# A change to a kernel

A Trainium2 kernel in raw Bass. Each change is traced through the code before it is run; then its result is given, and at the end why.

## The inputs

From the reference program:

~~~python
kernel_name = 'mk_dlrm_tower_d1_rec_r8_8f63c8'
~~~

The reference program's inputs, by name, type and shape:

~~~text
r_dense_features: float32 [2048, 128]
ids: int32 [2048, 26]
tbl_0: float32 [1250, 128]
tbl_1: float32 [1000, 128]
tbl_2: float32 [1250, 128]
tbl_3: float32 [12500, 128]
tbl_4: float32 [1250, 128]
tbl_5: float32 [1000, 128]
tbl_6: float32 [125000, 128]
tbl_7: float32 [1000, 128]
tbl_8: float32 [1250, 128]
tbl_9: float32 [1000, 128]
tbl_10: float32 [12500, 128]
tbl_11: float32 [1250, 128]
tbl_12: float32 [1250, 128]
tbl_13: float32 [1250, 128]
tbl_14: float32 [1250, 128]
tbl_15: float32 [1250, 128]
tbl_16: float32 [1250, 128]
tbl_17: float32 [1000, 128]
tbl_18: float32 [1250, 128]
tbl_19: float32 [1250, 128]
tbl_20: float32 [1000, 128]
tbl_21: float32 [1250, 128]
tbl_22: float32 [1000, 128]
tbl_23: float32 [12500, 128]
tbl_24: float32 [1000, 128]
tbl_25: float32 [1000, 128]
W_top1: float32 [607, 512]
b_top1: float32 [512]
W_top2: float32 [512, 256]
b_top2: float32 [256]
W_top3: float32 [256, 1]
~~~

## The kernel

This version passes the check below.

~~~python
from contextlib import ExitStack
import numpy as np
import concourse.bass as bass
from concourse import mybir
F32, F32R, I32 = mybir.dt.float32, mybir.dt.float32r, mybir.dt.int32
ALU = mybir.AluOpType
P = 128
BATCH, D, FEATURES = 2048, 128, 26
TILES = BATCH // P
PER_BLOCK = 2
BLOCKS = TILES // PER_BLOCK
LAST = BLOCKS - 1
COLS = PER_BLOCK * P
VECTORS = FEATURES + 1
HALF = (VECTORS - 1) // 2
PAIRS = VECTORS * HALF
H1, H2 = 512, 256
LAYER1, LAYER2 = H1 // P, H2 // P
LAYERS = LAYER1 + LAYER2 + 1
FIRST_OUTS, LAST_OUTS = range(1), range(1, LAYER1)
PRODUCT_FEATURES = [1, 5, 7, 9, 17, 20, 22, 24]
ROW_FEATURES = [f for f in range(FEATURES) if f not in PRODUCT_FEATURES]
N_ROW, N_PRODUCT = len(ROW_FEATURES), len(PRODUCT_FEATURES)
SLOT_VECTORS = [0] + [f + 1 for f in ROW_FEATURES] + [f + 1 for f in PRODUCT_FEATURES]
PRODUCT_SLOT = 1 + N_ROW
TABLE_ROWS = 1000
CHUNKS = -(-TABLE_ROWS // P)
ROWS_K = TABLE_ROWS // CHUNKS
ROWS_SPRAY = ROWS_K - ROWS_K % 16
HOT = 3
HIGH, LOW = range(2)
SPREAD = 2
SPREADS = N_PRODUCT // SPREAD
SPREAD_PLACES = 2
PART_PAIRS = [(HIGH, HIGH), (HIGH, LOW), (LOW, HIGH)]
GROUPS = [list(range(a, min(a + 4, PRODUCT_SLOT))) for a in range(0, PRODUCT_SLOT, 4)]
N_GROUPS = len(GROUPS)
EVEN_GROUPS, ODD_GROUPS = (N_GROUPS + 1) // 2, N_GROUPS // 2
IN_QUAD = 4
QUADS = P // IN_QUAD
PER_BANK = 4
FILLS = QUADS // PER_BANK
DOT_BANKS = 3
SQUARE = IN_QUAD * VECTORS
WINDOW = 32
SHARE = 2
WRAPPED = VECTORS + HALF
WRAP_SPRAY = 16
F_PER_K = P // HALF
K_PAIRS = F_PER_K * HALF
K_TILES = 1 + PAIRS // K_PAIRS
SCRATCH_STORES = 2 * IN_QUAD
HIDDEN_LOADS = K_TILES - 1
WEIGHT_LOADS = 7
AGAIN_LOADS = 4
WEIGHT_SPLITS = 3
SPLIT_AFTER = 5
def pair_rows():
    at = {}
    for a in range(VECTORS):
        for b in range(a + 1, VECTORS):
            at[a, b] = D + len(at)
    rows = []
    for f in range(VECTORS):
        for k in range(1, HALF + 1):
            pair = SLOT_VECTORS[f], SLOT_VECTORS[(f + k) % VECTORS]
            rows.append(at[min(pair), max(pair)])
    return rows
def build(nc, dense, ids, ids_by_feature, tables, W1, b1, W2, b2, W3, y):
    with ExitStack() as ctx:
        def sb(name, shape, dt=F32):
            return ctx.enter_context(nc.sbuf_tensor(name, shape, dt))
        def sb_split(name, shape):
            with nc.sbuf_tensor("whole_" + name, shape, F32) as whole:
                pass
            low = sb("low_" + name, shape, F32R)
            return whole, [sb("high_" + name, shape, F32R), low]
        def sem(name):
            return ctx.enter_context(nc.semaphore(name))
        def bank(name):
            return ctx.enter_context(nc.psum_tensor(name, [P, 512], F32))
        all_ids = sb("all_ids", [P, TILES, FEATURES], I32)
        tile_ids = sb("tile_ids", [P, PER_BLOCK, FEATURES], I32)
        spread_ids = sb("spread_ids", [P, SPREAD_PLACES, SPREAD, COLS], I32)
        rows = sb("rows", [P, PER_BLOCK, PRODUCT_SLOT, D])
        whole_tables, parts = sb_split("tables", [P, N_PRODUCT, CHUNKS, D])
        with nc.sbuf_tensor("last_weights", [P, HOT * CHUNKS * COLS], F32) as last_weights:
            pass
        one_hot = sb("one_hot", [P, HOT, CHUNKS, COLS], F32R)
        chunk_row = sb("chunk_row", [P, CHUNKS])
        identity = sb("identity", [P, P])
        combined = sb("combined", [P, PER_BLOCK, P, WINDOW])
        ahead = sb("ahead", [P, N_PRODUCT, P])
        dots = sb("dots", [P, SHARE * VECTORS, PER_BLOCK * QUADS])
        whole0, hidden0 = sb_split("hidden0", [P, K_TILES, COLS])
        whole1, hidden1 = sb_split("hidden1", [P, LAYER1, COLS])
        hidden2 = sb("hidden2", [P, LAYER2, PER_BLOCK, P])
        whole_w1, w1 = sb_split("w1", [P, K_TILES, H1])
        whole_w2, w2 = sb_split("w2", [P, LAYER1, H2])
        w3 = sb("w3", [P, LAYER2])
        bias1 = sb("bias1", [P, LAYER1])
        bias2 = sb("bias2", [P, LAYER2])
        y_sb = sb("y_sb", [P, TILES])
        w1_again = whole1[:].rearrange("p k s -> p (k s)")[:, 0:H1]
        last_w1 = last_weights[:, 0:K_TILES * H1].rearrange("p (k n) -> p k n", k=K_TILES)
        last_w1_again = last_weights[:, K_TILES * H1:(K_TILES + 1) * H1]
        last_w2 = last_weights[:, (K_TILES + 1) * H1:(K_TILES + 1) * H1 + LAYER1 * H2].rearrange("p (k n) -> p k n", k=LAYER1)
        scratch = nc.dram_tensor("scratch", (WINDOW, WRAPPED, IN_QUAD, PER_BLOCK * QUADS), F32).ap()
        turned = [bank(f"turned{i}") for i in range(2)]
        looked_up = [bank(f"looked_up{i}") for i in range(2)]
        group_bank = [turned[0], turned[1], looked_up[0], looked_up[1], turned[0]]
        dot_bank = [bank("dot_bank0"), bank("dot_bank1"), turned[1]]
        mlp_bank = [bank(f"mlp_bank{i}") for i in range(2)]
        layer1_bank = mlp_bank + looked_up
        ids_loaded = sem("ids_loaded")
        spread_loaded = [sem(f"spread_loaded{i}") for i in range(SPREAD_PLACES)]
        weights_loaded = sem("weights_loaded")
        weights_folded = sem("weights_folded")
        weights_high = sem("weights_high")
        weights_split = sem("weights_split")
        last_weights_loaded = sem("last_weights_loaded")
        last_weights_folded = sem("last_weights_folded")
        zeros_cleared = sem("zeros_cleared")
        pairs_may_split = sem("pairs_may_split")
        pairs_high = sem("pairs_high")
        pairs_split = sem("pairs_split")
        hidden1_high = sem("hidden1_high")
        hidden1_split = sem("hidden1_split")
        dense_high = sem("dense_high")
        table_loaded = [sem(f"table_loaded{n}") for n in range(N_PRODUCT)]
        high_part_made = sem("high_part_made")
        table_split = sem("table_split")
        identity_cleared = sem("identity_cleared")
        constants_ready = sem("constants_ready")
        tile_may_start = sem("tile_may_start")
        ids_copied = sem("ids_copied")
        tile_ids_ready = sem("tile_ids_ready")
        gathered = [[sem(f"gathered{u}_{g}") for g in range(N_GROUPS)] for u in range(PER_BLOCK)]
        dense_loaded = [sem(f"dense_loaded{u}") for u in range(PER_BLOCK)]
        one_hot_ready = sem("one_hot_ready")
        product_done = sem("product_done")
        product_copied = sem("product_copied")
        ahead_moved = sem("ahead_moved")
        turned_done = sem("turned_done")
        even_copied = sem("even_copied")
        odd_copied = sem("odd_copied")
        dense_kept = sem("dense_kept")
        dots_done = sem("dots_done")
        dots_copied = sem("dots_copied")
        dots_may_change = sem("dots_may_change")
        scratch_stored = sem("scratch_stored")
        hidden_loaded = [sem(f"hidden_loaded{k}") for k in range(HIDDEN_LOADS)]
        scratch_left = sem("scratch_left")
        layer_done = sem("layer_done")
        layer_copied = sem("layer_copied")
        y_stored = sem("y_stored")
        block = ctx.enter_context(nc.Block())
        TURNS = PER_BLOCK * N_GROUPS
        DOT_FILLS = PER_BLOCK * FILLS
        ids_by_tile = ids.rearrange("(p t) f -> p t f", t=TILES)
        dense_by_tile = dense.rearrange("(p t) d -> p t d", t=TILES)
        def columns(ap, only):
            if only is None:
                return ap
            return ap.rearrange("k (j u i) -> k u j i", j=IN_QUAD, u=PER_BLOCK)[:, only]
        def vectors(u):
            return combined[:, u, :, 0:VECTORS]
        def tile_columns(ap, only):
            return ap[:, 0:COLS] if only is None else ap[:, 0:P]
        @block.sync
        def _(sp):
            def load_dense(m, u):
                sp.dma_start(rows[:, u, 0:1, :],
                             dense_by_tile[:, bass.ds(m * PER_BLOCK + u, 1), :]).then_inc(dense_loaded[u], 16)
            def load_spread_ids(m, q):
                i = q % SPREAD_PLACES
                sp.dma_start(spread_ids[:, i], ids_by_feature[bass.ds(m, 1), q * SPREAD:(q + 1) * SPREAD, :].rearrange(
                    "m f s -> m (f s)").to_broadcast([P, SPREAD * COLS]).rearrange(
                    "p (f s) -> p f s", f=SPREAD)).then_inc(spread_loaded[i], 16)
            def load_table(n):
                t = tables[PRODUCT_FEATURES[n]]
                t = t.rearrange("(p c) d -> p c d", c=CHUNKS)
                for a, b in ((0, ROWS_SPRAY), (ROWS_SPRAY, ROWS_K)):
                    sp.dma_start(whole_tables[a:b, n, :, :], t[a:b]).then_inc(table_loaded[n], 16)
            def load_weights(to_w1, to_again, to_w2, loaded):
                sp.dma_start(to_w1[:, 0, :], W1[0:D, :]).then_inc(loaded, 16)
                sp.dma_start(to_again, W1[D + PAIRS:D + PAIRS + D, :]).then_inc(loaded, 16)
                sp.dma_start(to_w1[0:K_PAIRS, 1:K_TILES, :],
                             W1[D:D + PAIRS, :].rearrange("(k p) n -> p k n", p=K_PAIRS)).then_inc(loaded, 16)
                sp.dma_start(to_w2, W2.rearrange("(k p) n -> p k n", p=P)).then_inc(loaded, 16)
            def next_spread_ids(m, spreads):
                for q in spreads:
                    sp.wait_ge(one_hot_ready, m * N_PRODUCT + (q - SPREAD_PLACES + 1) * SPREAD)
                    load_spread_ids(m + q // SPREADS, q % SPREADS)
            def next_dense(m, u):
                sp.wait_ge(turned_done, m * TURNS + (u + 1) * N_GROUPS)
                load_dense(m + 1, u)
            def through_scratch(n, fills, first, only):
                s = slice(0, PER_BLOCK * QUADS) if only is None else slice(only * QUADS, (only + 1) * QUADS)
                if not first:
                    for k in range(HIDDEN_LOADS):
                        sp.wait_ge(hidden_loaded[k], n * 16)
                        sp.sem_inc(scratch_left, 1)
                sp.wait_ge(dots_copied, fills)
                for j in range(IN_QUAD):
                    c = j % SHARE * VECTORS
                    sp.dma_start(scratch[:, 1:VECTORS, j, s],
                                 dots[WINDOW * j:WINDOW * (j + 1), c + 1:c + VECTORS, s]).then_inc(scratch_stored, 16)
                    r = VECTORS - WRAP_SPRAY
                    sp.dma_start(scratch[r:VECTORS, VECTORS:WRAPPED, j, s],
                                 dots[WINDOW * j + r:WINDOW * j + VECTORS, c:c + HALF, s]).then_inc(scratch_stored, 16)
                sp.wait_ge(scratch_stored, (n + 1) * SCRATCH_STORES * 16)
                if not first:
                    sp.wait_ge(layer_done, (n - 1) * LAYERS + LAYER1)
                for k in range(HIDDEN_LOADS):
                    step = WRAPPED + 1
                    at = step * F_PER_K * k + 1
                    own = scratch.rearrange("f g j s -> (f g) j s")[at:at + step * F_PER_K, :, s]
                    if only is None:
                        own = own.rearrange("(f k) j s -> f k (j s)", k=step)[:, 0:HALF]
                        sp.dma_start(whole0[0:K_PAIRS, 1 + k, :], own).then_inc(hidden_loaded[k], 16)
                    else:
                        to = whole0[0:K_PAIRS, 1 + k, :].rearrange("p (j u i) -> p j u i", j=IN_QUAD, u=PER_BLOCK)
                        own = own.rearrange("(f k) j s -> f k j s", k=step)[:, 0:HALF]
                        sp.dma_start(to[:, :, only, :], own).then_inc(hidden_loaded[k], 16)
            sp.dma_start(all_ids[:], ids_by_tile).then_inc(ids_loaded, 16)
            load_spread_ids(0, 0)
            load_table(0)
            load_spread_ids(0, 1)
            for n in range(1, HOT):
                load_table(n)
            load_dense(0, 0)
            next_spread_ids(0, range(SPREAD_PLACES, SPREAD_PLACES + 1))
            for n in range(HOT, N_PRODUCT):
                load_table(n)
            next_spread_ids(0, range(SPREAD_PLACES + 1, SPREADS + SPREAD_PLACES))
            load_dense(0, 1)
            load_weights(whole_w1, w1_again, whole_w2[:], weights_loaded)
            with nc.allow_non_contiguous_dma(reason="a few hundred words of biases, once"):
                sp.dma_start(w3[:], W3.rearrange("(k p) o -> p (k o)", p=P)).then_inc(weights_loaded, 16)
                sp.dma_start(bias1[:], b1.rearrange("(k p) -> p k", p=P)).then_inc(weights_loaded, 16)
                sp.dma_start(bias2[:], b2.rearrange("(k p) -> p k", p=P)).then_inc(weights_loaded, 16)
            def steady(m, first):
                next_dense(m, 0)
                next_spread_ids(m + 1, range(SPREAD_PLACES, SPREADS + SPREAD_PLACES))
                next_dense(m, 1)
                through_scratch(m, (m + 1) * DOT_FILLS, first, None)
            steady(0, True)
            with sp.Fori(1, BLOCKS - 2) as m:
                steady(m, False)
            next_dense(LAST - 1, 0)
            next_spread_ids(LAST, range(SPREAD_PLACES, SPREADS))
            sp.wait_ge(product_done, BLOCKS * N_PRODUCT)
            load_weights(last_w1, last_w1_again, last_w2, last_weights_loaded)
            next_dense(LAST - 1, 1)
            through_scratch(LAST - 1, LAST * DOT_FILLS, False, None)
            through_scratch(LAST, LAST * DOT_FILLS + FILLS, False, 0)
            through_scratch(LAST + 1, BLOCKS * DOT_FILLS, False, 1)
            sp.wait_ge(layer_copied, (BLOCKS + 1) * LAYERS)
            sp.dma_start(y.rearrange("(p t) o -> p (t o)", t=TILES), y_sb[:]).then_inc(y_stored, 16)
            sp.wait_ge(y_stored, 16)
        @block.gpsimd
        def _(pool):
            def gather_tile(m, u, first):
                if not first:
                    pool.wait_ge(turned_done, (m - 1) * TURNS + (u + 1) * N_GROUPS)
                    pool.sem_inc(tile_may_start, 1)
                nc.gpsimd.tensor_copy(tile_ids[:, u, :], all_ids[:, bass.ds(m * PER_BLOCK + u, 1), :].rearrange(
                    "p t f -> p (t f)")).then_inc(ids_copied, 1)
                pool.wait_ge(ids_copied, m * PER_BLOCK + u + 1)
                pool.sem_inc(tile_ids_ready, 1)
                for g, slots in enumerate(GROUPS):
                    for slot in slots:
                        if slot == 0:
                            continue
                        f = ROW_FEATURES[slot - 1]
                        nc.gpsimd.indirect_dma_start(
                            rows[:, u, slot, :], None, tables[f][:, :],
                            bass.IndirectOffsetOnAxis(ap=tile_ids[:, u, f:f + 1], axis=0)).then_inc(gathered[u][g], 16)
            nc.gpsimd.memset(identity[:], 0.0).then_inc(identity_cleared, 1)
            nc.gpsimd.memset(combined[:, :, :, VECTORS:], 0.0).then_inc(zeros_cleared, 1)
            nc.gpsimd.iota(chunk_row[:], pattern=[[1, CHUNKS]], base=0, channel_multiplier=CHUNKS,
                           allow_small_or_imprecise_dtypes=True).then_inc(constants_ready, 1)
            pool.wait_ge(identity_cleared, 1)
            nc.gpsimd.affine_select(out=identity[:], in_=identity[:], compare_op=ALU.not_equal, fill=1.0, base=0,
                                    pattern=[[-1, P]], channel_multiplier=1).then_inc(constants_ready, 1)
            pool.wait_ge(ids_loaded, 16)
            for u in range(PER_BLOCK):
                gather_tile(0, u, True)
            with pool.Fori(1, BLOCKS) as m:
                for u in range(PER_BLOCK):
                    gather_tile(m, u, False)
        @block.tensor
        def _(pe):
            def look_up_products(m, first):
                for n in range(N_PRODUCT):
                    pe.wait_ge(one_hot_ready, m * N_PRODUCT + n + 1)
                    if first:
                        pe.wait_ge(table_split, n + 1)
                    if n >= 2:
                        pe.wait_ge(product_copied, m * N_PRODUCT + n - 1)
                    for part in (HIGH, LOW):
                        for c in range(CHUNKS):
                            last = nc.tensor.matmul(looked_up[n % 2][:, 0:COLS], parts[part][0:ROWS_K, n, c, :],
                                                    one_hot[0:ROWS_K, n % HOT, c, :],
                                                    start=(part == HIGH and c == 0),
                                                    stop=(part == LOW and c == CHUNKS - 1))
                    last.then_inc(product_done, 1)
            def turn_tile(m, u, products, first=False):
                if not first:
                    pe.wait_ge(dots_copied, (m * PER_BLOCK + u) * FILLS)
                pe.wait_ge(dense_loaded[u], (m + 1) * 16)
                for g, slots in enumerate(GROUPS):
                    if g == 2:
                        pe.wait_ge(product_copied, products)
                    pe.wait_ge(gathered[u][g], (m + 1) * 16 * (len(slots) - (g == 0)))
                    if g == 4:
                        pe.wait_ge(even_copied, (m * PER_BLOCK + u) * EVEN_GROUPS + 1)
                    for q, slot in enumerate(slots):
                        last = nc.tensor.transpose(group_bank[g][:, q * P:(q + 1) * P], rows[:, u, slot, :], identity[:])
                    last.then_inc(turned_done, 1)
            def dot_tile(m, u):
                pe.wait_ge(even_copied, (m * PER_BLOCK + u + 1) * EVEN_GROUPS)
                pe.wait_ge(odd_copied, (m * PER_BLOCK + u + 1) * ODD_GROUPS)
                if u == 0:
                    pe.wait_ge(product_copied, (m + 1) * N_PRODUCT)
                else:
                    pe.wait_ge(ahead_moved, m + 1)
                for b in range(FILLS):
                    if b >= DOT_BANKS:
                        pe.wait_ge(dots_copied, m * DOT_FILLS + u * FILLS + b - DOT_BANKS + 1)
                    for q in range(PER_BANK):
                        at = (b * PER_BANK + q) * IN_QUAD
                        last = nc.tensor.matmul(dot_bank[b % DOT_BANKS][:, q * SQUARE:(q + 1) * SQUARE],
                                                combined[:, u, at:at + IN_QUAD, :].rearrange("d j s -> d (j s)"),
                                                vectors(u)[:, at:at + IN_QUAD, :], start=True, stop=True)
                    last.then_inc(dots_done, 1)
            def layer1(n, first, outs=range(LAYER1)):
                pe.wait_ge(dense_kept, n + 1)
                pe.wait_ge(pairs_split, n + 1)
                if first:
                    pe.wait_ge(weights_split, WEIGHT_SPLITS)
                for o in outs:
                    if not first or o >= 2:
                        pe.wait_ge(layer_copied, n * LAYERS + max(0, o - 1))
                    for k in range(K_TILES):
                        rows_k = P if k == 0 else K_PAIRS
                        for w, x in PART_PAIRS:
                            last = nc.tensor.matmul(mlp_bank[o % 2][:, 0:COLS], w1[w][0:rows_k, k, o * P:(o + 1) * P],
                                                    hidden0[x][0:rows_k, k, :], start=(k == 0 and w == x),
                                                    stop=(k == K_TILES - 1 and w == LOW))
                    last.then_inc(layer_done, 1)
            def layer1_of_tile(n, only):
                pe.wait_ge(last_weights_loaded, AGAIN_LOADS * 16)
                pe.wait_ge(last_weights_folded, 1)
                pe.wait_ge(dense_kept, BLOCKS)
                pe.wait_ge(layer_copied, n * LAYERS)
                for k in range(K_TILES):
                    if k > 0:
                        pe.wait_ge(hidden_loaded[k - 1], (n + 1) * 16)
                    rows_k = P if k == 0 else K_PAIRS
                    for o in range(LAYER1):
                        last = nc.tensor.matmul(layer1_bank[o][:, 0:P].rearrange("h (j i) -> h j i", j=IN_QUAD),
                                                last_w1[0:rows_k, k, o * P:(o + 1) * P],
                                                columns(whole0[0:rows_k, k, :], only),
                                                start=(k == 0), stop=(k == K_TILES - 1))
                        if k == K_TILES - 1:
                            last.then_inc(layer_done, 1)
            def layer2(n):
                pe.wait_ge(hidden1_split, n + 1)
                for o in range(LAYER2):
                    for k in range(LAYER1):
                        for w, x in PART_PAIRS:
                            last = nc.tensor.matmul(mlp_bank[o % 2][:, 0:COLS], w2[w][:, k, o * P:(o + 1) * P],
                                                    hidden1[x][:, k, :], start=(k == 0 and w == x),
                                                    stop=(k == LAYER1 - 1 and w == LOW))
                    last.then_inc(layer_done, 1)
            def layer2_of_tile(n):
                for o in range(LAYER2):
                    for k in range(LAYER1):
                        if o == 0:
                            pe.wait_ge(layer_copied, n * LAYERS + k + 1)
                        last = nc.tensor.matmul(mlp_bank[o % 2][:, 0:P], last_w2[:, k, o * P:(o + 1) * P],
                                                whole1[:, k, 0:P], start=(k == 0), stop=(k == LAYER1 - 1))
                    last.then_inc(layer_done, 1)
            def layer3(n, only=None):
                pe.wait_ge(layer_copied, n * LAYERS + LAYER1 + LAYER2)
                for u in (range(PER_BLOCK) if only is None else [only]):
                    for k in range(LAYER2):
                        last = nc.tensor.matmul(mlp_bank[0][:, u:u + 1], hidden2[:, k, u, :], w3[:, k:k + 1],
                                                start=(k == 0), stop=(k == LAYER2 - 1))
                last.then_inc(layer_done, 1)
            pe.wait_ge(zeros_cleared, 1)
            look_up_products(0, True)
            turn_tile(0, 0, N_PRODUCT, True)
            dot_tile(0, 0)
            turn_tile(0, 1, N_PRODUCT)
            dot_tile(0, 1)
            look_up_products(1, False)
            def steady(m, first):
                turn_tile(m, 0, (m + 1) * N_PRODUCT)
                if not first:
                    layer2(m - 2)
                dot_tile(m, 0)
                if not first:
                    layer3(m - 2)
                look_up_products(m + 1, False)
                turn_tile(m, 1, (m + 2) * N_PRODUCT)
                layer1(m - 1, first, outs=FIRST_OUTS)
                dot_tile(m, 1)
                layer1(m - 1, first, outs=LAST_OUTS)
            steady(1, True)
            with pe.Fori(2, LAST) as m:
                steady(m, False)
            turn_tile(LAST, 0, BLOCKS * N_PRODUCT)
            layer2(LAST - 2)
            dot_tile(LAST, 0)
            layer3(LAST - 2)
            layer1(LAST - 1, False)
            turn_tile(LAST, 1, BLOCKS * N_PRODUCT)
            dot_tile(LAST, 1)
            layer2(LAST - 1)
            layer3(LAST - 1)
            for u in range(PER_BLOCK):
                layer1_of_tile(LAST + u, u)
                layer2_of_tile(LAST + u)
                layer3(LAST + u, u)
        def group_views(u, g):
            slots = GROUPS[g]
            n = len(slots)
            return (vectors(u)[:, :, slots[0]:slots[0] + n],
                    group_bank[g][:, 0:n * P].rearrange("d (s p) -> d p s", s=n))
        @block.scalar
        def _(act):
            def copy_products(m, features=range(N_PRODUCT)):
                for n in features:
                    act.wait_ge(product_done, m * N_PRODUCT + n + 1)
                    nc.scalar.copy(vectors(0)[:, :, PRODUCT_SLOT + n], looked_up[n % 2][:, 0:P])
                    nc.scalar.copy(ahead[:, n, :], looked_up[n % 2][:, P:COLS]).then_inc(product_copied, 1)
            def move_ahead(m, products):
                act.wait_ge(product_copied, products)
                act.sem_inc(dots_may_change, 1)
                nc.scalar.copy(vectors(1)[:, :, PRODUCT_SLOT:VECTORS],
                               ahead[:].rearrange("d n p -> d p n")).then_inc(ahead_moved, 1)
            def copy_turned(m, u):
                for g in range(1, N_GROUPS, 2):
                    act.wait_ge(turned_done, m * TURNS + u * N_GROUPS + g + 1)
                    to, of = group_views(u, g)
                    nc.scalar.copy(to, of).then_inc(odd_copied, 1)
            def copy_dots(m, u, first):
                if u == 0 and not first:
                    act.wait_ge(scratch_stored, m * SCRATCH_STORES * 16)
                    act.sem_inc(dots_may_change, 1)
                for b in range(FILLS):
                    act.wait_ge(dots_done, m * DOT_FILLS + u * FILLS + b + 1)
                    at = u * QUADS + b * PER_BANK
                    for h in range(IN_QUAD // SHARE):
                        r, c = h * SHARE * WINDOW, h * SHARE * VECTORS
                        last = nc.scalar.copy(dots[r:r + SHARE * WINDOW, :, at:at + PER_BANK],
                                              dot_bank[b % DOT_BANKS][r:r + SHARE * WINDOW, 0:PER_BANK * SQUARE].rearrange(
                                                  "p (q c) -> p c q", q=PER_BANK)[:, c:c + SHARE * VECTORS, :])
                    last.then_inc(dots_copied, 1)
            def high_pairs(n):
                for k in range(HIDDEN_LOADS):
                    act.wait_ge(hidden_loaded[k], (n + 1) * 16)
                    act.sem_inc(pairs_may_split, 1)
                nc.scalar.copy(hidden0[HIGH][0:K_PAIRS, 1:K_TILES, :], whole0[0:K_PAIRS, 1:K_TILES, :]).then_inc(pairs_high, 1)
            def high_hidden1(n):
                act.wait_ge(layer_copied, n * LAYERS + LAYER1)
                nc.scalar.copy(hidden1[HIGH][:], whole1[:]).then_inc(hidden1_high, 1)
            for n in range(N_PRODUCT):
                act.wait_ge(table_loaded[n], 32)
                nc.scalar.copy(parts[HIGH][0:ROWS_K, n, :, :], whole_tables[0:ROWS_K, n, :, :]).then_inc(high_part_made, 1)
            copy_products(0)
            move_ahead(0, N_PRODUCT)
            copy_turned(0, 0)
            copy_dots(0, 0, True)
            copy_turned(0, 1)
            copy_dots(0, 1, True)
            copy_products(1)
            move_ahead(1, 2 * N_PRODUCT)
            act.wait_ge(weights_loaded, WEIGHT_LOADS * 16)
            nc.scalar.copy(w2[HIGH][:], whole_w2[:]).then_inc(weights_high, 1)
            nc.scalar.copy(w1[HIGH][0:K_PAIRS, 1:K_TILES, :], whole_w1[0:K_PAIRS, 1:K_TILES, :]).then_inc(weights_high, 1)
            act.wait_ge(weights_folded, 1)
            nc.scalar.copy(w1[HIGH][:, 0, :], whole_w1[:, 0, :]).then_inc(weights_high, 1)
            def steady(m):
                copy_turned(m, 0)
                copy_dots(m, 0, False)
                copy_products(m + 1, range(SPLIT_AFTER))
                high_pairs(m - 1)
                copy_products(m + 1, range(SPLIT_AFTER, N_PRODUCT))
                copy_turned(m, 1)
                copy_dots(m, 1, False)
                move_ahead(m + 1, (m + 2) * N_PRODUCT)
                high_hidden1(m - 1)
            with act.Fori(1, LAST) as m:
                steady(m)
            copy_turned(LAST, 0)
            copy_dots(LAST, 0, False)
            high_pairs(LAST - 1)
            copy_turned(LAST, 1)
            copy_dots(LAST, 1, False)
            high_hidden1(LAST - 1)
        @block.vector
        def _(dve):
            def make_low_part(n):
                dve.wait_ge(table_loaded[n], 32)
                dve.wait_ge(high_part_made, n + 1)
                nc.vector.tensor_tensor(parts[LOW][0:ROWS_K, n, :, :], whole_tables[0:ROWS_K, n, :, :],
                                        parts[HIGH][0:ROWS_K, n, :, :], ALU.subtract).then_inc(table_split, 1)
            def make_one_hots(m, n, first):
                q = n // SPREAD
                i = q % SPREAD_PLACES
                if n % SPREAD == 0:
                    dve.wait_ge(spread_loaded[i], (m * (SPREADS // SPREAD_PLACES) + q // SPREAD_PLACES + 1) * 16)
                if n >= HOT:
                    dve.wait_ge(product_done, m * N_PRODUCT + n - HOT + 1)
                elif not first:
                    dve.wait_ge(product_done, m * N_PRODUCT)
                for c in range(CHUNKS):
                    last = nc.vector.tensor_scalar(one_hot[:, n % HOT, c, :], spread_ids[:, i, n % SPREAD, :],
                                                   chunk_row[:, c:c + 1], None, ALU.is_equal)
                last.then_inc(one_hot_ready, 1)
            def copy_turned(m, u, first=False):
                if u == 0 and not first:
                    dve.wait_ge(dense_kept, m)
                for g in range(0, N_GROUPS, 2):
                    dve.wait_ge(turned_done, m * TURNS + u * N_GROUPS + g + 1)
                    to, of = group_views(u, g)
                    nc.vector.tensor_copy(to, of).then_inc(even_copied, 1)
            def keep_dense(m, first):
                dve.wait_ge(even_copied, (m * PER_BLOCK + 1) * EVEN_GROUPS + 1)
                if not first:
                    dve.wait_ge(layer_done, (m - 1) * LAYERS + LAYER1)
                if m is LAST:
                    for u in range(PER_BLOCK):
                        last = nc.vector.tensor_copy(columns(whole0[:, 0, :], u),
                                                     vectors(u)[:, :, 0].rearrange("d (i j) -> d j i", j=IN_QUAD))
                    last.then_inc(dense_kept, 1)
                    return
                for u in range(PER_BLOCK):
                    nc.vector.tensor_copy(columns(hidden0[HIGH][:, 0, :], u), vectors(u)[:, :, 0].rearrange(
                        "d (i j) -> d j i", j=IN_QUAD)).then_inc(dense_high, 1)
                dve.wait_ge(dense_high, (m + 1) * PER_BLOCK)
                for u in range(PER_BLOCK):
                    last = nc.vector.tensor_tensor(columns(hidden0[LOW][:, 0, :], u),
                                                   vectors(u)[:, :, 0].rearrange("d (i j) -> d j i", j=IN_QUAD),
                                                   columns(hidden0[HIGH][:, 0, :], u), ALU.subtract)
                last.then_inc(dense_kept, 1)
            def low_pairs(n):
                dve.wait_ge(pairs_high, n + 1)
                nc.vector.tensor_tensor(hidden0[LOW][0:K_PAIRS, 1:K_TILES, :], whole0[0:K_PAIRS, 1:K_TILES, :],
                                        hidden0[HIGH][0:K_PAIRS, 1:K_TILES, :], ALU.subtract).then_inc(pairs_split, 1)
            def low_hidden1(n):
                dve.wait_ge(hidden1_high, n + 1)
                nc.vector.tensor_tensor(hidden1[LOW][:], whole1[:], hidden1[HIGH][:], ALU.subtract).then_inc(hidden1_split, 1)
            def relu_layer1(n, only=None):
                for o in range(LAYER1):
                    dve.wait_ge(layer_done, n * LAYERS + o + 1)
                    of = mlp_bank[o % 2] if only is None else layer1_bank[o]
                    nc.vector.tensor_scalar(tile_columns(whole1[:, o, :], only), tile_columns(of, only),
                                            bias1[:, o:o + 1], 0.0, ALU.add, ALU.max).then_inc(layer_copied, 1)
            def relu_layer2(n, only=None):
                for o in range(LAYER2):
                    dve.wait_ge(layer_done, n * LAYERS + LAYER1 + o + 1)
                    of = tile_columns(mlp_bank[o % 2], only)
                    to = hidden2[:, o, :, :].rearrange("h u (i j) -> h j u i", j=IN_QUAD)
                    if only is None:
                        of = of.rearrange("h (j u i) -> h j u i", j=IN_QUAD, u=PER_BLOCK)
                    else:
                        of, to = of.rearrange("h (j i) -> h j i", j=IN_QUAD), to[:, :, only, :]
                    nc.vector.tensor_scalar(to, of, bias2[:, o:o + 1], 0.0, ALU.add, ALU.max).then_inc(layer_copied, 1)
            def copy_y(n, only=None):
                dve.wait_ge(layer_done, (n + 1) * LAYERS)
                if only is None:
                    to, of = y_sb[:, bass.ds(n * PER_BLOCK, PER_BLOCK)], mlp_bank[0][:, 0:PER_BLOCK]
                else:
                    t = LAST * PER_BLOCK + only
                    to, of = y_sb[:, t:t + 1], mlp_bank[0][:, only:only + 1]
                nc.vector.tensor_copy(to, of).then_inc(layer_copied, 1)
            dve.wait_ge(constants_ready, 2)
            for n in range(N_PRODUCT):
                make_one_hots(0, n, True)
                make_low_part(n)
            copy_turned(0, 0, True)
            for n in range(HOT):
                make_one_hots(1, n, False)
            copy_turned(0, 1)
            keep_dense(0, True)
            for n in range(HOT, N_PRODUCT):
                make_one_hots(1, n, False)
            dve.wait_ge(weights_loaded, WEIGHT_LOADS * 16)
            nc.vector.tensor_tensor(whole_w1[:, 0, :], whole_w1[:, 0, :], w1_again, ALU.add).then_inc(weights_folded, 1)
            dve.wait_ge(weights_high, WEIGHT_SPLITS)
            nc.vector.tensor_tensor(w2[LOW][:], whole_w2[:], w2[HIGH][:], ALU.subtract).then_inc(weights_split, 1)
            nc.vector.tensor_tensor(w1[LOW][0:K_PAIRS, 1:K_TILES, :], whole_w1[0:K_PAIRS, 1:K_TILES, :],
                                    w1[HIGH][0:K_PAIRS, 1:K_TILES, :], ALU.subtract).then_inc(weights_split, 1)
            nc.vector.tensor_tensor(w1[LOW][:, 0, :], whole_w1[:, 0, :], w1[HIGH][:, 0, :],
                                    ALU.subtract).then_inc(weights_split, 1)
            def steady(m, first):
                copy_turned(m, 0)
                if not first:
                    relu_layer2(m - 2)
                for n in range(HOT):
                    make_one_hots(m + 1, n, False)
                if not first:
                    copy_y(m - 2)
                for n in range(HOT, N_PRODUCT):
                    make_one_hots(m + 1, n, False)
                low_pairs(m - 1)
                copy_turned(m, 1)
                relu_layer1(m - 1)
                keep_dense(m, False)
                low_hidden1(m - 1)
            steady(1, True)
            with dve.Fori(2, LAST) as m:
                steady(m, False)
            copy_turned(LAST, 0)
            relu_layer2(LAST - 2)
            copy_y(LAST - 2)
            low_pairs(LAST - 1)
            dve.wait_ge(last_weights_loaded, AGAIN_LOADS * 16)
            nc.vector.tensor_tensor(last_w1[:, 0, :], last_w1[:, 0, :], last_w1_again, ALU.add).then_inc(last_weights_folded, 1)
            relu_layer1(LAST - 1)
            copy_turned(LAST, 1)
            keep_dense(LAST, False)
            low_hidden1(LAST - 1)
            relu_layer2(LAST - 1)
            copy_y(LAST - 1)
            for u in range(PER_BLOCK):
                relu_layer1(LAST + u, u)
                relu_layer2(LAST + u, u)
                copy_y(LAST + u, u)
_INS = (['r_dense_features', 'ids'] + [f'tbl_{i}' for i in range(FEATURES)]
        + ['W_top1', 'b_top1', 'W_top2', 'b_top2', 'W_top3'])
def kernel(**inputs):
    import concourse.bacc as bacc
    from concourse.bass_utils import run_bass_kernel_spmd as run
    nc = bacc.Bacc("TRN2", target_bir_lowering=False, num_devices=1)
    order = list(range(D)) + pair_rows() + list(range(D + PAIRS, D + PAIRS + D))
    arrays, args = {}, {}
    for name in _INS:
        a = np.asarray(inputs[name])
        if name == 'W_top1':
            a = a[np.array(order)]
        a = np.ascontiguousarray(a)
        arrays["in_" + name] = a
        args[name] = nc.dram_tensor("in_" + name, a.shape, mybir.dt.from_np(a.dtype), kind="ExternalInput").ap()
    a = np.asarray(inputs['ids'])[:, PRODUCT_FEATURES].reshape(P, BLOCKS, PER_BLOCK, N_PRODUCT)
    a = np.ascontiguousarray(a.transpose(1, 3, 2, 0).reshape(BLOCKS, N_PRODUCT, COLS))
    arrays["in_ids_by_feature"] = a
    by_feature = nc.dram_tensor("in_ids_by_feature", a.shape, mybir.dt.from_np(a.dtype), kind="ExternalInput").ap()
    y = nc.dram_tensor("out_y", (BATCH, 1), F32, kind="ExternalOutput").ap()
    build(nc, args['r_dense_features'], args['ids'], by_feature, [args[f'tbl_{i}'] for i in range(FEATURES)],
          args['W_top1'], args['b_top1'], args['W_top2'], args['b_top2'], args['W_top3'], y)
    return run(nc, [arrays], core_ids=[0]).results[0]["out_y"]
~~~

## The check

Each version is built for the chip and then run in the instruction-level simulator with its race detector on. The run must end, and the outputs must be finite and agree with the reference within bounds. A version can fail by a data race, a semaphore race, a deadlock, NaN or inf, wrong values, a read of memory that it has not written, or a refusal by the build. The simulator fills memory that was never written with NaN and refuses most reads of bytes that still belong to an earlier tile.

## Change 1, to the kernel above

~~~diff
--- before.py
+++ after.py
@@ -42,10 +42,10 @@
 FILLS = QUADS // PER_BANK
 DOT_BANKS = 3
 SQUARE = IN_QUAD * VECTORS
-WINDOW = 32
-SHARE = 2
 WRAPPED = VECTORS + HALF
+SPRAY = 32
 WRAP_SPRAY = 16
+MARGIN = SPRAY - VECTORS
 F_PER_K = P // HALF
 K_PAIRS = F_PER_K * HALF
 K_TILES = 1 + PAIRS // K_PAIRS
@@ -79,8 +79,8 @@
             return ctx.enter_context(nc.semaphore(name))
         def bank(name):
             return ctx.enter_context(nc.psum_tensor(name, [P, 512], F32))
-        all_ids = sb("all_ids", [P, TILES, FEATURES], I32)
-        tile_ids = sb("tile_ids", [P, PER_BLOCK, FEATURES], I32)
+        all_ids = sb("all_ids", [P, TILES, N_ROW], I32)
+        tile_ids = sb("tile_ids", [P, PER_BLOCK, N_ROW], I32)
         spread_ids = sb("spread_ids", [P, SPREAD_PLACES, SPREAD, COLS], I32)
         rows = sb("rows", [P, PER_BLOCK, PRODUCT_SLOT, D])
         whole_tables, parts = sb_split("tables", [P, N_PRODUCT, CHUNKS, D])
@@ -89,12 +89,25 @@
         one_hot = sb("one_hot", [P, HOT, CHUNKS, COLS], F32R)
         chunk_row = sb("chunk_row", [P, CHUNKS])
         identity = sb("identity", [P, P])
-        combined = sb("combined", [P, PER_BLOCK, P, WINDOW])
+        combined = sb("combined", [P, PER_BLOCK, P, VECTORS])
+        with nc.sbuf_tensor("high_hidden1", [P, LAYER1, COLS], F32R) as high_hidden1:
+            pass
         ahead = sb("ahead", [P, N_PRODUCT, P])
-        dots = sb("dots", [P, SHARE * VECTORS, PER_BLOCK * QUADS])
-        whole0, hidden0 = sb_split("hidden0", [P, K_TILES, COLS])
-        whole1, hidden1 = sb_split("hidden1", [P, LAYER1, COLS])
-        hidden2 = sb("hidden2", [P, LAYER2, PER_BLOCK, P])
+        dots = sb("dots", [P, SQUARE, PER_BLOCK * QUADS])
+        with nc.sbuf_tensor("whole_hidden0", [P, K_TILES, COLS], F32) as whole0:
+            pass
+        low_hidden0 = sb("low_hidden0", [P, K_TILES, COLS], F32R)
+        high_dense = sb("high_dense", [P, COLS], F32R)
+        with nc.sbuf_tensor("hidden2", [P, LAYER2, PER_BLOCK, P], F32) as hidden2:
+            pass
+        high_pairs = sb("high_pairs", [P, HIDDEN_LOADS, COLS], F32R)
+        def hidden0(part, rows_k, k):
+            if part == LOW:
+                return low_hidden0[0:rows_k, k, :]
+            return high_dense[:] if k == 0 else high_pairs[0:rows_k, k - 1, :]
+        with nc.sbuf_tensor("whole_hidden1", [P, LAYER1, COLS], F32) as whole1:
+            pass
+        hidden1 = [high_hidden1, sb("low_hidden1", [P, LAYER1, COLS], F32R)]
         whole_w1, w1 = sb_split("w1", [P, K_TILES, H1])
         whole_w2, w2 = sb_split("w2", [P, LAYER1, H2])
         w3 = sb("w3", [P, LAYER2])
@@ -105,7 +118,7 @@
         last_w1 = last_weights[:, 0:K_TILES * H1].rearrange("p (k n) -> p k n", k=K_TILES)
         last_w1_again = last_weights[:, K_TILES * H1:(K_TILES + 1) * H1]
         last_w2 = last_weights[:, (K_TILES + 1) * H1:(K_TILES + 1) * H1 + LAYER1 * H2].rearrange("p (k n) -> p k n", k=LAYER1)
-        scratch = nc.dram_tensor("scratch", (WINDOW, WRAPPED, IN_QUAD, PER_BLOCK * QUADS), F32).ap()
+        scratch = nc.dram_tensor("scratch", (MARGIN + SPRAY, WRAPPED, IN_QUAD, PER_BLOCK * QUADS), F32).ap()
         turned = [bank(f"turned{i}") for i in range(2)]
         looked_up = [bank(f"looked_up{i}") for i in range(2)]
         group_bank = [turned[0], turned[1], looked_up[0], looked_up[1], turned[0]]
@@ -120,10 +133,10 @@
         weights_split = sem("weights_split")
         last_weights_loaded = sem("last_weights_loaded")
         last_weights_folded = sem("last_weights_folded")
-        zeros_cleared = sem("zeros_cleared")
         pairs_may_split = sem("pairs_may_split")
         pairs_high = sem("pairs_high")
         pairs_split = sem("pairs_split")
+        hidden1_may_split = sem("hidden1_may_split")
         hidden1_high = sem("hidden1_high")
         hidden1_split = sem("hidden1_split")
         dense_high = sem("dense_high")
@@ -163,8 +176,6 @@
             if only is None:
                 return ap
             return ap.rearrange("k (j u i) -> k u j i", j=IN_QUAD, u=PER_BLOCK)[:, only]
-        def vectors(u):
-            return combined[:, u, :, 0:VECTORS]
         def tile_columns(ap, only):
             return ap[:, 0:COLS] if only is None else ap[:, 0:P]
         @block.sync
@@ -203,18 +214,19 @@
                         sp.sem_inc(scratch_left, 1)
                 sp.wait_ge(dots_copied, fills)
                 for j in range(IN_QUAD):
-                    c = j % SHARE * VECTORS
-                    sp.dma_start(scratch[:, 1:VECTORS, j, s],
-                                 dots[WINDOW * j:WINDOW * (j + 1), c + 1:c + VECTORS, s]).then_inc(scratch_stored, 16)
-                    r = VECTORS - WRAP_SPRAY
-                    sp.dma_start(scratch[r:VECTORS, VECTORS:WRAPPED, j, s],
-                                 dots[WINDOW * j + r:WINDOW * j + VECTORS, c:c + HALF, s]).then_inc(scratch_stored, 16)
+                    before = MARGIN if j == IN_QUAD - 1 else 0
+                    a, r, c = VECTORS * j - before, MARGIN - before, VECTORS * j
+                    sp.dma_start(scratch[r:r + SPRAY, 1:VECTORS, j, s],
+                                 dots[a:a + SPRAY, c + 1:c + VECTORS, s]).then_inc(scratch_stored, 16)
+                    a, r = VECTORS * (j + 1) - WRAP_SPRAY, MARGIN + VECTORS - WRAP_SPRAY
+                    sp.dma_start(scratch[r:r + WRAP_SPRAY, VECTORS:WRAPPED, j, s],
+                                 dots[a:a + WRAP_SPRAY, c:c + HALF, s]).then_inc(scratch_stored, 16)
                 sp.wait_ge(scratch_stored, (n + 1) * SCRATCH_STORES * 16)
                 if not first:
                     sp.wait_ge(layer_done, (n - 1) * LAYERS + LAYER1)
                 for k in range(HIDDEN_LOADS):
                     step = WRAPPED + 1
-                    at = step * F_PER_K * k + 1
+                    at = MARGIN * WRAPPED + step * F_PER_K * k + 1
                     own = scratch.rearrange("f g j s -> (f g) j s")[at:at + step * F_PER_K, :, s]
                     if only is None:
                         own = own.rearrange("(f k) j s -> f k (j s)", k=step)[:, 0:HALF]
@@ -276,9 +288,8 @@
                         f = ROW_FEATURES[slot - 1]
                         nc.gpsimd.indirect_dma_start(
                             rows[:, u, slot, :], None, tables[f][:, :],
-                            bass.IndirectOffsetOnAxis(ap=tile_ids[:, u, f:f + 1], axis=0)).then_inc(gathered[u][g], 16)
+                            bass.IndirectOffsetOnAxis(ap=tile_ids[:, u, slot - 1:slot], axis=0)).then_inc(gathered[u][g], 16)
             nc.gpsimd.memset(identity[:], 0.0).then_inc(identity_cleared, 1)
-            nc.gpsimd.memset(combined[:, :, :, VECTORS:], 0.0).then_inc(zeros_cleared, 1)
             nc.gpsimd.iota(chunk_row[:], pattern=[[1, CHUNKS]], base=0, channel_multiplier=CHUNKS,
                            allow_small_or_imprecise_dtypes=True).then_inc(constants_ready, 1)
             pool.wait_ge(identity_cleared, 1)
@@ -331,9 +342,9 @@
                         pe.wait_ge(dots_copied, m * DOT_FILLS + u * FILLS + b - DOT_BANKS + 1)
                     for q in range(PER_BANK):
                         at = (b * PER_BANK + q) * IN_QUAD
-                        last = nc.tensor.matmul(dot_bank[b % DOT_BANKS][:, q * SQUARE:(q + 1) * SQUARE],
-                                                combined[:, u, at:at + IN_QUAD, :].rearrange("d j s -> d (j s)"),
-                                                vectors(u)[:, at:at + IN_QUAD, :], start=True, stop=True)
+                        quad = combined[:, u, at:at + IN_QUAD, :].rearrange("d j s -> d (j s)")
+                        last = nc.tensor.matmul(dot_bank[b % DOT_BANKS][0:SQUARE, q * SQUARE:(q + 1) * SQUARE], quad, quad,
+                                                start=True, stop=True)
                     last.then_inc(dots_done, 1)
             def layer1(n, first, outs=range(LAYER1)):
                 pe.wait_ge(dense_kept, n + 1)
@@ -347,7 +358,7 @@
                         rows_k = P if k == 0 else K_PAIRS
                         for w, x in PART_PAIRS:
                             last = nc.tensor.matmul(mlp_bank[o % 2][:, 0:COLS], w1[w][0:rows_k, k, o * P:(o + 1) * P],
-                                                    hidden0[x][0:rows_k, k, :], start=(k == 0 and w == x),
+                                                    hidden0(x, rows_k, k), start=(k == 0 and w == x),
                                                     stop=(k == K_TILES - 1 and w == LOW))
                     last.then_inc(layer_done, 1)
             def layer1_of_tile(n, only):
@@ -390,7 +401,6 @@
                         last = nc.tensor.matmul(mlp_bank[0][:, u:u + 1], hidden2[:, k, u, :], w3[:, k:k + 1],
                                                 start=(k == 0), stop=(k == LAYER2 - 1))
                 last.then_inc(layer_done, 1)
-            pe.wait_ge(zeros_cleared, 1)
             look_up_products(0, True)
             turn_tile(0, 0, N_PRODUCT, True)
             dot_tile(0, 0)
@@ -428,19 +438,19 @@
         def group_views(u, g):
             slots = GROUPS[g]
             n = len(slots)
-            return (vectors(u)[:, :, slots[0]:slots[0] + n],
+            return (combined[:, u, :, slots[0]:slots[0] + n],
                     group_bank[g][:, 0:n * P].rearrange("d (s p) -> d p s", s=n))
         @block.scalar
         def _(act):
             def copy_products(m, features=range(N_PRODUCT)):
                 for n in features:
                     act.wait_ge(product_done, m * N_PRODUCT + n + 1)
-                    nc.scalar.copy(vectors(0)[:, :, PRODUCT_SLOT + n], looked_up[n % 2][:, 0:P])
+                    nc.scalar.copy(combined[:, 0, :, PRODUCT_SLOT + n], looked_up[n % 2][:, 0:P])
                     nc.scalar.copy(ahead[:, n, :], looked_up[n % 2][:, P:COLS]).then_inc(product_copied, 1)
             def move_ahead(m, products):
                 act.wait_ge(product_copied, products)
                 act.sem_inc(dots_may_change, 1)
-                nc.scalar.copy(vectors(1)[:, :, PRODUCT_SLOT:VECTORS],
+                nc.scalar.copy(combined[:, 1, :, PRODUCT_SLOT:VECTORS],
                                ahead[:].rearrange("d n p -> d p n")).then_inc(ahead_moved, 1)
             def copy_turned(m, u):
                 for g in range(1, N_GROUPS, 2):
@@ -454,18 +464,17 @@
                 for b in range(FILLS):
                     act.wait_ge(dots_done, m * DOT_FILLS + u * FILLS + b + 1)
                     at = u * QUADS + b * PER_BANK
-                    for h in range(IN_QUAD // SHARE):
-                        r, c = h * SHARE * WINDOW, h * SHARE * VECTORS
-                        last = nc.scalar.copy(dots[r:r + SHARE * WINDOW, :, at:at + PER_BANK],
-                                              dot_bank[b % DOT_BANKS][r:r + SHARE * WINDOW, 0:PER_BANK * SQUARE].rearrange(
-                                                  "p (q c) -> p c q", q=PER_BANK)[:, c:c + SHARE * VECTORS, :])
-                    last.then_inc(dots_copied, 1)
-            def high_pairs(n):
+                    nc.scalar.copy(dots[0:SQUARE, :, at:at + PER_BANK],
+                                   dot_bank[b % DOT_BANKS][0:SQUARE, 0:PER_BANK * SQUARE].rearrange(
+                                       "p (q c) -> p c q", q=PER_BANK)).then_inc(dots_copied, 1)
+            def split_pairs(n):
                 for k in range(HIDDEN_LOADS):
                     act.wait_ge(hidden_loaded[k], (n + 1) * 16)
                     act.sem_inc(pairs_may_split, 1)
-                nc.scalar.copy(hidden0[HIGH][0:K_PAIRS, 1:K_TILES, :], whole0[0:K_PAIRS, 1:K_TILES, :]).then_inc(pairs_high, 1)
-            def high_hidden1(n):
+                nc.scalar.copy(high_pairs[0:K_PAIRS], whole0[0:K_PAIRS, 1:K_TILES, :]).then_inc(pairs_high, 1)
+            def split_hidden1(n, moved):
+                act.wait_ge(ahead_moved, moved)
+                act.sem_inc(hidden1_may_split, 1)
                 act.wait_ge(layer_copied, n * LAYERS + LAYER1)
                 nc.scalar.copy(hidden1[HIGH][:], whole1[:]).then_inc(hidden1_high, 1)
             for n in range(N_PRODUCT):
@@ -488,20 +497,20 @@
                 copy_turned(m, 0)
                 copy_dots(m, 0, False)
                 copy_products(m + 1, range(SPLIT_AFTER))
-                high_pairs(m - 1)
+                split_pairs(m - 1)
                 copy_products(m + 1, range(SPLIT_AFTER, N_PRODUCT))
                 copy_turned(m, 1)
                 copy_dots(m, 1, False)
                 move_ahead(m + 1, (m + 2) * N_PRODUCT)
-                high_hidden1(m - 1)
+                split_hidden1(m - 1, m + 2)
             with act.Fori(1, LAST) as m:
                 steady(m)
             copy_turned(LAST, 0)
             copy_dots(LAST, 0, False)
-            high_pairs(LAST - 1)
+            split_pairs(LAST - 1)
             copy_turned(LAST, 1)
             copy_dots(LAST, 1, False)
-            high_hidden1(LAST - 1)
+            split_hidden1(LAST - 1, BLOCKS)
         @block.vector
         def _(dve):
             def make_low_part(n):
@@ -536,22 +545,22 @@
                 if m is LAST:
                     for u in range(PER_BLOCK):
                         last = nc.vector.tensor_copy(columns(whole0[:, 0, :], u),
-                                                     vectors(u)[:, :, 0].rearrange("d (i j) -> d j i", j=IN_QUAD))
+                                                     combined[:, u, :, 0].rearrange("d (i j) -> d j i", j=IN_QUAD))
                     last.then_inc(dense_kept, 1)
                     return
                 for u in range(PER_BLOCK):
-                    nc.vector.tensor_copy(columns(hidden0[HIGH][:, 0, :], u), vectors(u)[:, :, 0].rearrange(
+                    nc.vector.tensor_copy(columns(high_dense[:], u), combined[:, u, :, 0].rearrange(
                         "d (i j) -> d j i", j=IN_QUAD)).then_inc(dense_high, 1)
                 dve.wait_ge(dense_high, (m + 1) * PER_BLOCK)
                 for u in range(PER_BLOCK):
-                    last = nc.vector.tensor_tensor(columns(hidden0[LOW][:, 0, :], u),
-                                                   vectors(u)[:, :, 0].rearrange("d (i j) -> d j i", j=IN_QUAD),
-                                                   columns(hidden0[HIGH][:, 0, :], u), ALU.subtract)
+                    last = nc.vector.tensor_tensor(columns(low_hidden0[:, 0, :], u),
+                                                   combined[:, u, :, 0].rearrange("d (i j) -> d j i", j=IN_QUAD),
+                                                   columns(high_dense[:], u), ALU.subtract)
                 last.then_inc(dense_kept, 1)
             def low_pairs(n):
                 dve.wait_ge(pairs_high, n + 1)
-                nc.vector.tensor_tensor(hidden0[LOW][0:K_PAIRS, 1:K_TILES, :], whole0[0:K_PAIRS, 1:K_TILES, :],
-                                        hidden0[HIGH][0:K_PAIRS, 1:K_TILES, :], ALU.subtract).then_inc(pairs_split, 1)
+                nc.vector.tensor_tensor(low_hidden0[0:K_PAIRS, 1:K_TILES, :], whole0[0:K_PAIRS, 1:K_TILES, :],
+                                        high_pairs[0:K_PAIRS], ALU.subtract).then_inc(pairs_split, 1)
             def low_hidden1(n):
                 dve.wait_ge(hidden1_high, n + 1)
                 nc.vector.tensor_tensor(hidden1[LOW][:], whole1[:], hidden1[HIGH][:], ALU.subtract).then_inc(hidden1_split, 1)
@@ -644,6 +653,8 @@
         a = np.asarray(inputs[name])
         if name == 'W_top1':
             a = a[np.array(order)]
+        if name == 'ids':
+            a = a[:, ROW_FEATURES]
         a = np.ascontiguousarray(a)
         arrays["in_" + name] = a
         args[name] = nc.dram_tensor("in_" + name, a.shape, mybir.dt.from_np(a.dtype), kind="ExternalInput").ap()
~~~

### Trace

1. Hunks in order:
 - Constants: `WINDOW`, `SHARE` go; `SPRAY = 32`, `MARGIN = 5` come.
 - `all_ids`, `tile_ids` shrink to N_ROW = 18 columns.
 - `combined` rows go from 32 to 27 words. `high_hidden1` is allocated and released just before `ahead`. `dots` becomes 108 columns.
 - `whole0` is released before `low_hidden0`; `high_dense` is new; `hidden2` is released before `high_pairs`; `whole1` is released before `low_hidden1`.
 - `scratch` gets 37 rows; stores and the `at` offset change.
 - `zeros_cleared`, its memset and its wait go. `hidden1_may_split` comes.
 - Gather index is `slot - 1`. Dot matmuls use `quad` twice into `[0:SQUARE]`. Layer 1 uses `hidden0(...)`. `copy_dots` is one copy.
 - `split_pairs`, `split_hidden1(n, moved)` replace the old functions; DVE operands are renamed; host `ids` is cut.

2. Ids. Host: `a = a[:, ROW_FEATURES]`, so column s-1 is ROW_FEATURES[s-1], which matches `tables[f]` with `f = ROW_FEATURES[slot - 1]`. `in_ids_by_feature` still starts from `inputs['ids']`, uncut. Copy shapes are [P, 18] on both sides. Consistent.

3. Removed memset. Who now reads columns 27 to 31 of `combined`? They no longer exist: `quad` is 4*27 = 108 words. All 27 slots are written: 0 to 18 by `copy_turned`, 19 to 26 by `copy_products` (u=0) or `move_ahead` (u=1), and `dot_tile` waits on `even_copied`, `odd_copied` and either `product_copied` or `ahead_moved`. The wait and the increment of `zeros_cleared` left together. No hang.

4. Dot operands. lhsT is [128,108], rhs [128,108], output [0:108, q*108:(q+1)*108]. Four fill 432 of 512 words in one bank. Output starts at partition 0. The ScalarE copy reads [0:108, 432] as (108, 108, 4) into `dots[0:108, :, at:at+4]`, again from partition 0. Shapes agree.

5. Stores to `scratch`. j=0: a=0, r=5, dots[0:32] to rows 5..36. j=2: a=54, rows up to 85, inside 108. j=3: before=5, a=76, r=0: dots[76:108] to rows 0..31, so partition 81+f lands on row 5+f. Wrap: j=0 a=11, r=16, so f=11..26 on rows 16..31, columns 27..39; j=3 a=92..107. Every f has row 5+f. Loads: at = 200 + 369k + 1, step 41, so element f starts at (5+f)*40 + f+1 and takes 13. f=13 ends at column 26, without wrap; f=14 reaches 27, which the wrap covers; f=26 reads 27..39. The last slice ends at 200+1107+1 = 1308, under 1480. Column 0 and unwritten wrap rows are not among the 13. Values hold.

6. Aliases. K_TILES = 4, HIDDEN_LOADS = 3. `whole0`/`low_hidden0` are 4096 B each at one address; `whole1`/`low_hidden1` likewise, as in the former in-place split. New: `high_hidden1` (4*256*4 = 4096 B) covers `ahead` (8*128*4 = 4096 B). `hidden2` (2*2*128*4 = 2048 B) covers the first two thirds of `high_pairs` (3072 B). Space falls overall, so no sum is needed.

7. `ahead` against `high_hidden1`. Does the high part overwrite `ahead` too early? m=1: `split_hidden1(0, 3)` waits `ahead_moved` ≥ 3; moves of blocks 0, 1, 2 give 3. m=6: 8, after block 7. Final call: BLOCKS = 8, already reached. Other direction: `copy_products(m+1)` writes `ahead` while `layer2(m-2)` may read `high_hidden1`. ACT waits `product_done` of block m+1, which PE issues after `layer2(m-2)`; matmuls complete in program order. `low_hidden1(m-2)` is behind `hidden1_split`, which layer 2 awaited. The tail has no more `ahead` writes. Ordered.

8. `hidden2` against `high_pairs`, loop trips. Writers: DVE `relu_layer2(m-2)` and ACT `split_pairs(m-1)`; readers: PE `layer3(m-2)`, DVE `low_pairs(m-1)`, PE `layer1(m-1)`.
 - m=3: PE runs `layer2(1)`, `dot_tile(3,0)`, `layer3(1)`, `look_up_products(4)`. ACT runs `copy_products(4, range(5))`, whose last wait is product_done ≥ 4*8+5 = 37, issued after `layer3(1)`. Only then comes `split_pairs(2)`. Ordered by that wait.
 - The reverse: `relu_layer2(2)` in trip 4 waits layer_done ≥ 19, from `layer2(2)` after all of `layer1(2)`. Ordered.

9. The same pair in the tail, LAST = 7. ACT:
 `copy_turned(LAST, 0)`, `copy_dots(LAST, 0, False)`, `split_pairs(LAST - 1)`.
 No `copy_products` stands between. PE: `turn_tile(7,0)`, `layer2(5)`, `dot_tile(7,0)`, `layer3(5)`, `layer1(6)`. What does ACT hold before writing `high_pairs[0:117]`?
 - turned_done up to group 3 of tile (7,0): before `layer2(5)`.
 - scratch_stored ≥ 7*8*16 = 896: stores of blocks 0..6.
 - dots_done ≥ 7*16+8 = 120: last fill of `dot_tile(7,0)`, issued before `layer3(5)`.
 - hidden_loaded[k] ≥ 112: loads of `through_scratch(6)`, behind dots_copied ≥ 112 and layer_done ≥ 5*7+4 = 39, the end of `layer1(5)`.
 None follows `layer3(5)`, whose `hidden2[:, k, u, :]` reads are issued after dots_done reaches 120.

10. Could DVE or SP supply the edge? DVE: `copy_turned(7,0)`, `relu_layer2(5)` (writes hidden2, waits layer_done 40 and 41), `copy_y(5)`, `low_pairs(6)`. The last of these waits on ACT, not the reverse. `dot_tile(7,0)` needs even_copied ≥ 45, incremented before `relu_layer2(5)`, so even the DVE write of `hidden2` is unordered with ACT's copy. SP's earlier waits in the tail are turned_done 65 and 70, one_hot_ready and product_done ≥ 64; block 7's lookups belong to PE trip 6, before `layer2(5)`. No path leads from `layer3(5)` or `relu_layer2(5)` to `split_pairs(6)`. Partitions 0..116 and the first 2048 B overlap: a write against a read and a write against a write.

11. Other new accesses. `high_dense` is separate, and `keep_dense` keeps its layer_done wait. In tile tails, `hidden2` is written after `layer1(6)`, with `high_pairs` dead. `w1_again` on `whole1` is loaded and folded before the first ReLU. These close.

12. Weighing: build, shapes, values and waits hold, and nothing deadlocks. In the steady loop the product wait protects the shared `hidden2`/`high_pairs` bytes; in the last block that wait is missing, and nothing orders the ACT write with PE's `layer3(5)` reads or DVE's ReLU write. In time the accesses may lie apart, but the ordering is absent on every schedule. Forecast: the race detector reports a data race there.

Verdict before the run: it fails with a data race (chance of passing: 10 in 100).

### Result

The version failed with a data race.

~~~text
RaceCondition: Single-core race (core 0)
WRITE(high_pairs) without proper synchronization with prior op READ(hidden2) which is PE instruction #2242, but this WRITE is only synchronized with PE instructions through #2241.
Prior Instruction I-1882 :  PE Matmult wait:S[layer_copied]>=41 out=[dt.float32@mlp_bank0_set:[[512, 128], [1, 1]]] in=[dt.float32@w3_set:[[2, 128], [1, 1]], dt.float32@hidden2_set:[[512, 128], [1, 128]]] start_tensor_calc=True stop_tensor_calc=False tile_size=(128, 128) tile_position=(0, 0) 
Current Instruction I-2424 : ACT TensorCopy out=[dt.float32r@high_pairs_set:[[768, 117], [1, 768]]] in=[dt.float32@whole_hidden0_set+256:[[1024, 117], [1, 768]]]  update:S[pairs_high]++1
~~~

## Trying a fix

Steps 9 and 10 found it: I-2424, ACT's write of high_pairs in `split_pairs(LAST - 1)`, holds PE only through #2241, while `layer3(LAST - 2)` first reads hidden2 at #2242. A wait for `layer_done` 42, the end of `layer3(5)`, must precede that write.

~~~diff
--- before.py
+++ after.py
@@ -508,4 +508,6 @@
             copy_turned(LAST, 0)
             copy_dots(LAST, 0, False)
+            act.wait_ge(layer_done, (LAST - 1) * LAYERS)
+            act.sem_inc(pairs_may_split, 1)
             split_pairs(LAST - 1)
             copy_turned(LAST, 1)
~~~

Count 42 comes from the last matmul of `layer3(5)`, which itself waited for `layer_copied` 41, so both the PE reads and the DVE ReLU writes precede the ACT copy. `layer3(5)` needs nothing that ACT does after `copy_dots(LAST, 0, False)`, so no cycle arises. All `layer_done` increments come from PE in order. `pairs_may_split` has no waiter. The remaining risk is a second race in the new aliases that the first report hid. Chance of passing: 88 in 100.

The patched version passed the check.

The run confirms that with count 42 nothing the check looks for remains; the patched version was not run on a chip. It cures the fault: ACT's write now follows the PE reads and, through them, the ReLU write. It gives up the overlap of ACT's last pair copy with `layer3(5)`. Separate space for `hidden2` would also remove the shared bytes, but it takes 2048 bytes more per partition. The tensors of change 1 already come to 211856 bytes per partition, so the sum would be 213904, above the roughly 208 KiB (212992 bytes) that the SBUF page of the Trainium skill gives as usable; other space would have to be found first. No run tested the added `sem_inc` alone, so its need is not proven.

## Why change 1 failed

The rule is that bytes shared by two buffers may be rewritten by one engine only after a semaphore, directly or through a chain of waits, shows that the other engines' last uses of the old contents are over. It comes from the message, and from the architecture page of the Trainium skill: engines run in parallel and only semaphores order them. A chip is exposed too: an early ACT copy would feed pair values to layer 3; no run shows how often.

Before the change, `hidden2` had its own space, so these lines needed no such order.

The trace in hindsight. Step 9 decided it, by listing ACT's waits in the tail before `split_pairs(6)` and finding none past dots_done 120. Recounting 37, 19, 896, 39, 112, 45, 65 and 70 agrees with the code. One sentence of step 6 is false: "Space falls overall, so no sum is needed." Per partition, `dots` grows by 54*64*4 = 13824 bytes, while `all_ids` saves 512, `tile_ids` 64, `combined` 5120, the shared `high_hidden1`/`ahead` 4096 and the shared `hidden2` 2048, in all 11840. Before any padding, the tensors need 1984 bytes more, so the sum was needed. The slip did not change the verdict, since the build accepted both versions.

Step 10's second pair, the DVE write by `relu_layer2(5)`, is not named by the message. It follows from the code, and the same wait orders it, because `layer3(5)` waits for that write. The pass of the patched version fits steps 2 to 5, 7, 8 and 11, and the aliases listed in step 6. No step rested on left-out lines.

To carry over. When two buffers are made to share bytes and the order rests on a wait inside some other loop step, check the peeled last block separately: there that step, and its wait, may be absent.
